# A change to a kernel

A Trainium2 kernel in raw Bass. Each change is traced through the code before it is run; then its result is given, and at the end why.

## The inputs

From the reference program:

~~~python
kernel_name = 'mk_adj_preln_d2_adj_r2_79a6ce'
~~~

The reference program's inputs, by name, type and shape:

~~~text
x: float32 [4096, 128]
adj: float32 [4096, 4096]
L0_gnn_W0: float32 [128, 128]
L0_gnn_b0: float32 [128]
L0_gnn_W1: float32 [128, 128]
L0_gnn_b1: float32 [128]
L1_gnn_W: float32 [128, 128]
L1_gnn_b: float32 [128]
~~~

## The kernel

This version passes the check below. Parts that the changes do not touch are left out, as marked.

~~~python
from contextlib import ExitStack
import concourse.bass as bass
from concourse import mybir
ALU = mybir.AluOpType
ACT = mybir.ActivationFunctionType
AX_X = mybir.AxisListType.X
F32 = mybir.dt.float32
F32R = mybir.dt.float32r
U8 = mybir.dt.uint8
U16 = mybir.dt.uint16
I32 = mybir.dt.int32
P = 128
EPS_LN = 1e-5
TINY = 2.0 ** -100
SAFE_SCORE = 60.0
def build(nc, x, adj, W0, b0, W1, b1, Wg, bg, out):
    N, E = x.shape
    assert E == P
    BW = 512
    NB = N // BW
    NJ = N // P
    RT = BW // P
    UNITS = NJ // 2
    CC = 1024
    NC = N // CC
    LOADS = NJ * NC
    CHUNKS, NATS, LEAD = 3, 2, 6
    SCALE = float(E) ** -0.5
    SLOTS = 4
    W = E + 1
    assert LOADS == NB * UNITS and NC * RT == UNITS
    x_rows = x.rearrange("(m p a) d -> p m (a d)", p=P, a=2)
    out_rows = out.rearrange("(m p a) d -> p m (a d)", p=P, a=2)
    adj_rows = adj.rearrange("(m p a) j -> m a p j", p=P, a=2)
    hiT_dram = nc.dram_tensor("hiT_scratch", [P, N], F32, kind="Internal").ap()
    loT_dram = nc.dram_tensor("loT_scratch", [P, N], F32, kind="Internal").ap()
    part_dram = nc.dram_tensor("part_scratch", [P, NB, NJ, W], F32, kind="Internal").ap()
    z_dram = nc.dram_tensor("z_scratch", [P, NB, RT, P], F32, kind="Internal").ap()
    x1_dram = nc.dram_tensor("x1_scratch", [P, NJ, P], F32, kind="Internal").ap()
    with ExitStack() as ctx:
        base = -(-nc.sbuf_base // 32) * 32
        at = {"next": base}
        SIZE = {F32: 4, F32R: 4, U8: 1, U16: 2, I32: 4}
        def place(name, shape, dt, offset=None):
            n = SIZE[dt]
            for s in shape[1:]:
                n *= s
            n = -(-n // 32) * 32
            if offset is None:
                offset = at["next"]
                at["next"] += n
            return nc.alloc_sbuf_tensor_at(name, list(shape), dt, offset=offset), offset, offset + n
        adjT, adjT_at, _ = place("adjT", [P, NB, UNITS, BW], U16)
        high, high_at, _ = place("high", [P, N], F32R)
        low, low_at, _ = place("low", [P, N], F32R)
        feat, feat_at, _ = place("feat", [P, NJ, W], F32)
        prob, prob_at, _ = place("prob", [P, 2, 2, BW], F32)
        mixed, mixed_at, _ = place("mixed", [P, RT, W], F32)
        ident, _, _ = place("ident", [P, P], F32)
        ones, _, _ = place("ones", [P, P], F32)
        WgT, _, _ = place("WgT", [P, P], F32)
        tiny_row, _, _ = place("tiny_row", [P, W], F32)
        deg_part, _, _ = place("deg_part", [P, NJ, NC], F32)
        attends, _, _ = place("attends", [P, NJ], F32)
        keeps, _, _ = place("keeps", [P, NJ], F32)
        deg, _, _ = place("deg", [P, NJ], F32)
        dinv, _, _ = place("dinv", [P, NJ], F32)
        norm, _, _ = place("norm", [P, NJ], F32)
        minus_half, _, _ = place("minus_half", [P, NJ], F32)
        rec, _, _ = place("rec", [P, RT], F32)
        share, _, _ = place("share", [P, RT], F32)
        stats, _, _ = place("stats", [P, RT, 6], F32)
        mean_var, _, _ = place("mean_var", [P, RT, 2], F32)
        var_eps, _, _ = place("var_eps", [P, RT], F32)
        rstd, _, _ = place("rstd", [P, RT], F32)
        row_scale, _, _ = place("row_scale", [P, RT], F32)
        row_shift, _, _ = place("row_shift", [P, RT], F32)
        largest, _, _ = place("largest", [P, 1], F32)
        top, _, _ = place("top", [1, 1], F32)
        all_safe, _, _ = place("all_safe", [1, 1], I32)
        own_at = at["next"]
        chunk, _, o = place("chunk", [P, CHUNKS, CC], F32, offset=own_at)
        nat, _, o = place("nat", [P, NATS, CC], U8, offset=o)
        lowT, lowT_at, o = place("lowT", [P, BW], F32R, offset=o)
        square, _, _ = place("square", [P, RT, P], F32, offset=lowT_at)
        feat_total, _, _ = place("feat_total", [P, RT, P], F32, offset=lowT_at)
        W1T_high, _, o = place("W1T_high", [P, P], F32R, offset=o)
        W1T_low, _, o = place("W1T_low", [P, P], F32R, offset=o)
        bias1, _, o = place("bias1", [P, P], F32, offset=o)
        assert o <= nc.sbuf_usable_end, o - nc.sbuf_usable_end
        highT, _, _ = place("highT", [P, BW], F32R, offset=mixed_at)
        x_block, _, o = place("x_block", [P, RT, P], F32, offset=own_at)
        part_in, _, o = place("part_in", [P, 2, RT, W], F32, offset=o)
        stage, _, o = place("stage", [P, 2, 2 * W], F32, offset=o)
        turned_prob, turned_prob_at, o = place("turned_prob", [P, 2, 2, 2 * P], F32, offset=o)
        others, others_at, o = place("others", [P, 2, RT, W], F32, offset=o)
        bg_all, _, o = place("bg_all", [P, P], F32, offset=o)
        assert o <= nc.sbuf_usable_end, o - nc.sbuf_usable_end
        expo, weights = prob[:, 0, :, :], prob[:, 1, :, :]
        z_rows = mixed[:, :, 0:E]
        z_all, _, _ = place("z_all", [P, NJ, P], F32, offset=feat_at)
        scan = prob[:, 0, :, :]
        row_max, max_all = prob[:, 1, 0, :], prob[:, 1, 1, :]
        z_high, _, _ = place("z_high", [P, NJ, P], F32R, offset=high_at)
        z_low, _, _ = place("z_low", [P, NJ, P], F32R, offset=low_at)
        x1, _, _ = place("x1", [P, NJ, P], F32, offset=feat_at)
        wide_a, _, _ = place("wide_a", [P, 2, BW], F32R, offset=turned_prob_at)
        wide_b, _, _ = place("wide_b", [P, 2, BW], F32R, offset=prob_at)
        res, _, _ = place("res", [P, 2, RT, P], F32, offset=others_at)
        aggT, _, _ = place("aggT", [P, BW], F32, offset=mixed_at)
        blk = UNITS * BW * 2
        x_in, _, _ = place("x_in", [P, NJ, P], F32, offset=adjT_at + 7 * blk)
        h_in, _, _ = place("h_in", [P, NJ, P], F32, offset=adjT_at + 6 * blk)
        o = adjT_at + 5 * blk
        w_in, _, o = place("w_in", [P, 3, P], F32, offset=o)
        W0T_high, _, o = place("W0T_high", [P, P], F32R, offset=o)
        W0T_low, _, o = place("W0T_low", [P, P], F32R, offset=o)
        bias0, _, o = place("bias0", [P, P], F32, offset=o)
        x_stats, _, o = place("x_stats", [P, NJ, 6], F32, offset=o)
        x_mv, _, o = place("x_mv", [P, NJ, 2], F32, offset=o)
        x_var, _, o = place("x_var", [P, NJ], F32, offset=o)
        x_rstd, _, o = place("x_rstd", [P, NJ], F32, offset=o)
        col0, _, o = place("col0", [P, NJ], F32, offset=o)
        col0_set, _, o = place("col0_set", [P, NJ], F32, offset=o)
        col0_sum, _, o = place("col0_sum", [P, 1], F32, offset=o)
        node, _, o = place("node", [P, NJ], I32, offset=o)
        nf_rows, _, o = place("nf_rows", [P, 1], F32, offset=o)
        node_f, _, o = place("node_f", [P, NJ], F32, offset=o)
        assert o <= adjT_at + 6 * blk
        def bank(name, shape):
            return ctx.enter_context(nc.psum_tensor(name, shape, F32))
        pS = bank("pS", [P, 2, 2, BW])
        pAcc = bank("pAcc", [P, 2, BW])
        pTurn = bank("pTurn", [P, BW])
        pMisc = bank("pMisc", [P, BW])
        def sem(name):
            return ctx.enter_context(nc.semaphore(name))
        def each(name, count):
            return [sem(f"{name}{k}") for k in range(count)]
        x_loaded, w_loaded, bias_loaded, col0_loaded = each("x_loaded", NJ // RT), sem("w_loaded"), sem("bias_loaded"), sem("col0_loaded")
        zeroed, consts_ready, node_ready = sem("zeroed"), sem("consts_ready"), sem("node_ready")
        x_stats_made, x_means_made, x_var_ready = sem("x_stats_made"), sem("x_means_made"), sem("x_var_ready")
        x_rstd_ready, h_ready, h_ready_late = sem("x_rstd_ready"), sem("h_ready"), sem("h_ready_late")
        w_turned, w_high_ready, w_low_ready = sem("w_turned"), sem("w_high_ready"), sem("w_low_ready")
        h_turned, high_ready, low_ready = sem("h_turned"), sem("high_ready"), sem("low_ready")
        col0_step, col0_counted, col0_total, nf_ready, rows_ready = (sem("col0_step"), sem("col0_counted"), sem("col0_total"),
                                                                     sem("nf_ready"), sem("rows_ready"))
        feat_made, feat_ready, feat_totalled = each("feat_made", 2), each("feat_ready", 2), each("feat_totalled", 2)
        tiny_made, tiny_ready, feat_ones = each("tiny_made", 2), each("tiny_ready", 2), sem("feat_ones")
        chunk_loaded, cast_done, mask_landed = each("chunk_loaded", CHUNKS), sem("cast_done"), each("mask_landed", RT)
        scores_ready, exp_ready, prob_ready, prob_used = (each("scores_ready", 2), each("exp_ready", 2),
                                                          each("prob_ready", 2), each("prob_used", 2))
        acc_kept, epi_step = each("acc_kept", 2), each("epi_step", 2)
        h1_turned, h1_high, h1_low, h1_stored = sem("h1_turned"), sem("h1_high"), sem("h1_low"), sem("h1_stored")
        h1_loaded, early_scores = each("h1_loaded", NB), sem("early_scores")
        norm_top, norm_turned, norm_row, range_known = sem("norm_top"), sem("norm_turned"), sem("norm_row"), sem("range_known")
        deg_summed, deg_ready, dinv_ready = sem("deg_summed"), sem("deg_ready"), sem("dinv_ready")
        scan_scores, masked, row_max_step, max_spread, shifted = (sem("scan_scores"), sem("masked"), sem("row_max_step"),
                                                                  sem("max_spread"), sem("shifted"))
        x_block_loaded, x1_made, x1_stored = sem("x_block_loaded"), sem("x1_made"), sem("x1_stored")
        x1_stats, x1_means, x1_var, x1_rstd = sem("x1_stats"), sem("x1_means"), sem("x1_var"), sem("x1_rstd")
        scale_ready, shift_ready, z_ready = sem("scale_ready"), sem("shift_ready"), sem("z_ready")
        self_loops, z_saved, z_back = sem("self_loops"), sem("z_saved"), sem("z_back")
        exp_turned, turned_ready, turned_used = sem("exp_turned"), sem("turned_ready"), sem("turned_used")
        part_kept, part_stored, part_loaded = sem("part_kept"), each("part_stored", 2), each("part_loaded", 2)
        others_step, others_ready = sem("others_step"), sem("others_ready")
        x1_loaded, bg_loaded, x1_biased = each("x1_loaded", NB), sem("bg_loaded"), sem("x1_biased")
        z_high_ready, z_low_ready = sem("z_high_ready"), sem("z_low_ready")
        wide_by_dve, wide_by_act, adj_used = sem("wide_by_dve"), sem("wide_by_act"), sem("adj_used")
        agg_kept, res_made, res_ready, res_stored = sem("agg_kept"), sem("res_made"), sem("res_ready"), each("res_stored", 2)
        GROUPS = NJ // RT
        EARLY = 2
        AHEAD = 4
        EPI = (7, 4)
        def wait(eng, s, value):
            if value > 0:
                eng.wait_ge(s, value)
        def load_of(k):
            b, c, tt = k // UNITS, k % UNITS // RT, k % RT
            return b, c, tt
        def group_bank(grp):
            return pS[:, (grp // 2) % 2, grp % 2, :]
        def feat_bank(L, grp):
            return pMisc[:, :] if L == 0 else (pMisc[:, :], pTurn[:, :], pAcc[:, 0, :], pAcc[:, 1, :])[grp] if grp < 4 else (pMisc, pTurn)[grp % 2][:, :]
        def adj_unit(b, u):
            return adjT[:, b, u, :].bitcast(U8).rearrange("p (i a) -> p a i", a=2)
        def adj_tile(b, t):
            return adj_unit(b, t // 2)[:, t % 2, :]
        def casts_before(g):
            return min(4 + g + min(g, LEAD - 4), LOADS)
        SEQ = [(b, u) for b in range(NB) for u in range(2 * b, UNITS)]
        TURNS = [g for g, (b, u) in enumerate(SEQ) if u >= 2 * b + 2]
        PAIR = {g: p for p, g in enumerate(TURNS)}
        PAIR_OF = {SEQ[g]: p for p, g in enumerate(TURNS)}
        ROW_END = [sum(UNITS - 2 * bb for bb in range(b + 1)) for b in range(NB)]
        TINY_AT = 10
        LEFT = NB - 2
        TAIL = {2: (6, "D"), 5: (6, "E"), 11: (6, "FG"), 17: (6, "H"), 20: (7, "A"), 23: (7, "B"), 26: (7, "C"), 29: (7, "D"),
                32: (7, "E"), 38: (7, "FG"), 44: (7, "H")}
        TAIL_HIGH = {13: 6, 40: 7}
        FIRST, LATE = 3, NJ - 2 * RT
        AGG = [(b, t) for b in range(FIRST) for t in range(LATE)] + [(b, t) for b in range(FIRST) for t in range(LATE, NJ)]
        AGG += [(b, t) for b in range(FIRST, NB) for t in range(NJ)]
        AGG_AT = {bt: k for k, bt in enumerate(AGG)}
        def wide_on_act(k):
            return k % 3 != 2 if k < FIRST * LATE else k % 2 == 1
        def wide_before(k):
            by_act = sum(wide_on_act(kk) for kk in range(k))
            return by_act, k - by_act
        def slot(k):
            return (wide_a if k % SLOTS < 2 else wide_b)[:, k % 2, :]
        def agg_bank(b):
            return pS[:, (b // 2) % 2, b % 2, :]
        def after_block(k, late):
            return {agg_done(b) - 1 + late: b for b in range(NB - 1)}.get(k)
        def post_at(b, v):
            n = len(range(2 * b + 2, UNITS))
            if n >= 8:
                return {0: "A", 1: "B", 2: "C", 3: "D", 4: "E", 6: "FG", 7: "H"}.get(v, "")
            return {6: ("A", "B", "C", "DE", "FG", "H"), 4: ("A", "BC", "DE", "FG"), 2: ("A", "BC")}[n][v]
        def project_bank(b, t):
            return pTurn if b == NB - 1 and t >= RT // 2 else pMisc
        def agg_done(b):
            return AGG_AT[b, NJ - 1] + 1
        def second_attention(eng, plain, guarded):
            eng.wait_ge(range_known, 1)
            safe = eng.value_load(all_safe[0:1, 0:1], min_val=0, max_val=1)
            with eng.If(safe == 1):
                plain()
            with eng.Else():
                guarded()
            eng.end_ifs()
# ... lines 233 to 236 left out
            def load_adj(k):
                b, c, tt = load_of(k)
                t = RT * b + tt
                wait(sp, cast_done, k - CHUNKS + 1)
                sp.dma_start(chunk[:, k % CHUNKS, :], adj_rows[t // 2, t % 2, :, c * CC:(c + 1) * CC])\
                    .then_inc(chunk_loaded[k % CHUNKS], 16)
            def turn_adj(k):
                b, c, tt = load_of(k)
                sp.wait_ge(cast_done, k + 1)
                if k == 5 * UNITS:
                    sp.wait_ge(rows_ready, 1)
                    sp.wait_ge(feat_ready[0], GROUPS)
                sp.dma_start_transpose(adjT[:, b, RT * c:RT * (c + 1), tt * P:(tt + 1) * P], nat[:, k % NATS, :].bitcast(U16))\
                    .then_inc(mask_landed[tt], 16)
            def store_h1(b):
                cols = slice(b * BW, (b + 1) * BW)
                sp.wait_ge(h1_high, b + 1)
                sp.dma_start(hiT_dram[:, cols], highT[:, :].bitcast(F32)).then_inc(h1_stored, 16)
                sp.wait_ge(h1_low, b + 1)
                sp.dma_start(loT_dram[:, cols], lowT[:, :].bitcast(F32)).then_inc(h1_stored, 16)
            def load_rows(grp):
                sp.dma_start(x_in[:, RT * grp:RT * (grp + 1), :].rearrange("p (m a) d -> p m (a d)", a=2),
                             x_rows[:, RT // 2 * grp:RT // 2 * (grp + 1), :]).then_inc(x_loaded[grp], 16)
# ... lines 260 to 283 left out
            def load_x(b):
                if b == 0:
                    sp.wait_ge(feat_ready[1], GROUPS)
                    sp.wait_ge(cast_done, LOADS)
                wait(sp, x1_stored, 16 * b)
                wait(sp, z_ready, b)
                sp.dma_start(x_block[:, :, :].rearrange("p (m a) d -> p m (a d)", a=2), x_rows[:, 2 * b:2 * b + 2, :])\
                    .then_inc(x_block_loaded, 16)
            def store_x1(b):
                sp.wait_ge(x1_made, b + 1)
                sp.dma_start(x1_dram[:, RT * b:RT * (b + 1), :], x_block[:, :, :]).then_inc(x1_stored, 16)
# ... lines 295 to 331 left out
            def x_normal(grp):
                pool.wait_ge(x_rstd_ready, grp + 1)
                for t in range(RT * grp, RT * (grp + 1)):
                    last = nc.gpsimd.tensor_scalar(h_in[:, t, :], x_in[:, t, :], x_mv[:, t, 0:1], x_rstd[:, t:t + 1],
                                                   ALU.subtract, ALU.mult)
                last.then_inc(h_ready_late, 1)
            def x_root(grp):
                tiles = slice(RT * grp, RT * (grp + 1))
                pool.wait_ge(x_var_ready, grp + 1)
                nc.gpsimd.tensor_tensor(x_rstd[:, tiles], x_var[:, tiles], minus_half[:, tiles], ALU.pow).then_inc(x_rstd_ready, 1)
            def add_total(L, grp):
                wait(pool, feat_totalled[L], grp - 1)
                before = feat[:, 0:RT, 0:E] if grp == 1 else feat_total[:, :, :]
                nc.gpsimd.tensor_tensor(feat_total[:, :, :], before, feat[:, RT * grp:RT * (grp + 1), 0:E], ALU.add)\
                    .then_inc(feat_totalled[L], 1)
            def root_x1(b):
                pool.wait_ge(x1_var, b + 1)
                wait(pool, shift_ready, b)
                nc.gpsimd.tensor_tensor(rstd[:, :], var_eps[:, :], minus_half[:, 0:RT], ALU.pow).then_inc(x1_rstd, 1)
# ... lines 351 to 354 left out
                def added(n):
                    j, b = parts[n]
                    if b == j - 1:
                        pool.wait_ge(others_ready, j)
                    else:
                        pool.wait_ge(others_step, n + 1 - (j - 1))
                def fetch(n):
                    j, b = parts[n]
                    for u in (2 * j, 2 * j + 1):
                        p = PAIR_OF[b, u]
                        pool.wait_ge(part_stored[p % 2], 16 * (p // 2 + 1))
                    if n >= 2:
                        added(n - 2)
                    pool.dma_start(part_in[:, n % 2, :, :], part_dram[:, b, RT * j:RT * (j + 1), :]).then_inc(part_loaded[n % 2], 16)
# ... lines 369 to 382 left out
            def totals():
                pool.wait_ge(epi_step[0], NB * EPI[0])
                for grp in range(1, GROUPS):
                    pool.wait_ge(feat_ready[1], grp + 1)
                    add_total(1, grp)
# ... lines 388 to 425 left out
            def cast_adj(k):
                b, c, tt = load_of(k)
                t = RT * b + tt
                act.wait_ge(chunk_loaded[k % CHUNKS], 16 * (k // CHUNKS + 1))
                if k >= NATS:
                    act.wait_ge(mask_landed[(k - NATS) % RT], 16 * ((k - NATS) // RT + 1))
                nc.scalar.activation(nat[:, k % NATS, :], chunk[:, k % CHUNKS, :], ACT.Copy,
                                     accum_out=deg_part[:, t, c:c + 1]).then_inc(cast_done, 1)
            def high_of_x(grp):
                act.wait_ge(h_turned, grp + 1)
                nc.scalar.activation(high[:, grp * BW:(grp + 1) * BW], pTurn[:, :], ACT.Relu).then_inc(high_ready, 1)
# ... lines 437 to 446 left out
            def keep_acc(L, b):
                act.wait_ge(prob_used[L], (b + 1) * UNITS)
                wait(act, h1_stored, 32 * b)
                wait(act, h1_low, b)
                nc.scalar.activation(mixed[:, :, :].rearrange("p (k t) d -> p k (t d)", k=2), pAcc[:, :, 0:2 * W],
                                     ACT.Copy).then_inc(acc_kept[L], 1)
            def high_of_h1(b):
                act.wait_ge(h1_turned, b + 1)
                act.wait_ge(epi_step[0], b * EPI[0] + 6)
                if b == NB - 1:
                    act.wait_ge(scores_ready[0], NB * UNITS)
                dst = highT[:, :] if b < NB - 1 else high[:, b * BW:(b + 1) * BW]
                nc.scalar.activation(dst, pTurn[:, :], ACT.Copy).then_inc(h1_high, 1)
            def high_of_z(grp, rows=z_rows):
                act.wait_ge(z_ready, grp + 1)
                nc.scalar.activation(z_high[:, RT * grp:RT * (grp + 1), :], rows, ACT.Relu).then_inc(z_high_ready, 1)
            def attention(L):
                for b in range(NB):
                    for u in range(UNITS):
                        g = b * UNITS + u
                        act.wait_ge(scores_ready[L], g + 1)
                        wait(act, prob_used[L], g - 1)
                        nc.scalar.activation(prob[:, u % 2, :, :], pS[:, u % 2, :, :], ACT.Exp,
                                             scale=SCALE).then_inc(exp_ready[L], 1)
                        if u == 0 and b > 0:
                            keep_acc(L, b - 1)
                        if b == 0 and u % 2 == 1 and u // 2 + 2 < GROUPS:
                            high_of_x(u // 2 + 2)
                        for k in range(casts_before(g), casts_before(g + 1)):
                            cast_adj(k)
                        if b > 0 and u == 6:
                            high_of_h1(b - 1)
            def keep_part(p):
                b, u = SEQ[TURNS[p]]
                act.wait_ge(turned_used, 2 * p + 2)
                wait(act, part_stored[p % 2], 16 * (p // 2))
                nc.scalar.activation(stage[:, p % 2, :], pMisc[:, 0:2 * W], ACT.Copy).then_inc(part_kept, 1)
                act.wait_ge(part_kept, p + 1)
                act.dma_start(part_dram[:, b, 2 * u:2 * u + 2, :].rearrange("p t d -> p (t d)"), stage[:, p % 2, :])\
                    .then_inc(part_stored[p % 2], 16)
# ... lines 487 to 523 left out
            def widen(k):
                b, t = AGG[k]
                if t // RT == b:
                    act.wait_ge(self_loops, b + 1)
                wait(act, adj_used, k - SLOTS + 1)
                nc.scalar.activation(slot(k), adj_tile(b, t), ACT.Copy).then_inc(wide_by_act, 1)
            def keep_agg(b, half=None):
                act.wait_ge(adj_used, agg_done(b))
                wait(act, res_made, b)
                cols = slice(0, BW) if half is None else slice(half * BW // 2, (half + 1) * BW // 2)
                nc.scalar.activation(aggT[:, cols], agg_bank(b)[:, cols], ACT.Copy).then_inc(agg_kept, 1)
# ... lines 535 to 544 left out
        def _(dve):
# ... lines 546 to 558 left out
            def x_normal(grp):
                dve.wait_ge(x_rstd_ready, grp + 1)
                for t in range(RT * grp, RT * (grp + 1)):
                    last = nc.vector.tensor_scalar(h_in[:, t, :], x_in[:, t, :], x_mv[:, t, 0:1], x_rstd[:, t:t + 1],
                                                   ALU.subtract, ALU.mult)
                last.then_inc(h_ready, 1)
            def low_of_x(grp):
                cols = slice(grp * BW, (grp + 1) * BW)
                dve.wait_ge(high_ready, grp + 1)
                nc.vector.scalar_tensor_tensor(out=low[:, cols], in0=pTurn[:, :], scalar=0.0,
                                               in1=high[:, cols].bitcast(F32), op0=ALU.max,
                                               op1=ALU.subtract).then_inc(low_ready, 1)
            def keep_feat(L, grp):
                dve.wait_ge(feat_made[L], grp + 1)
                row = bias0 if L == 0 else bias1
                nc.vector.tensor_tensor(feat[:, RT * grp:RT * (grp + 1), 0:E],
                                        feat_bank(L, grp).rearrange("p (t d) -> p t d", t=RT),
                                        row[:, :].rearrange("p (a d) -> p a d", a=1).broadcast_to([P, RT, P]),
                                        ALU.add).then_inc(feat_ready[L], 1)
# ... lines 578 to 623 left out
            def tiny(L):
                dve.wait_ge(tiny_made[L], 1)
                nc.vector.tensor_scalar(tiny_row[:, 0:E], pMisc[:, 0:E], TINY, None, ALU.mult).then_inc(tiny_ready[L], 1)
# ... lines 627 to 670 left out
            def norms(b, step):
                if step == 0:
                    dve.wait_ge(epi_step[0], b * EPI[0] + 5)
                    wait(dve, h1_stored, 32 * b)
                    nc.vector.tensor_tensor(square[:, :, :], mixed[:, :, 0:E], mixed[:, :, 0:E], ALU.mult)\
                        .then_inc(epi_step[0], 1)
                else:
                    dve.wait_ge(epi_step[0], b * EPI[0] + 6)
                    nc.vector.tensor_reduce(norm[:, RT * b:RT * (b + 1)], square[:, :, :], AX_X, ALU.add)\
                        .then_inc(epi_step[0], 1)
            def low_of_h1(b):
                dve.wait_ge(h1_high, b + 1)
                cols = slice(b * BW, (b + 1) * BW)
                part_high, part_low = (highT[:, :], lowT[:, :]) if b < NB - 1 else (high[:, cols], low[:, cols])
                nc.vector.tensor_tensor(part_low, pTurn[:, :], part_high.bitcast(F32), ALU.subtract).then_inc(h1_low, 1)
            def residual(b):
                dve.wait_ge(epi_step[1], (b + 1) * EPI[1])
                dve.wait_ge(x_block_loaded, 16 * (b + 1))
                nc.vector.tensor_tensor(x_block[:, :, :], x_block[:, :, :], mixed[:, :, 0:E], ALU.add).then_inc(x1_made, 1)
            def statistics(b):
                dve.wait_ge(x1_made, b + 1)
                for t in range(RT):
                    last = nc.vector.bn_stats(stats[:, t, :], x_block[:, t, :])
                last.then_inc(x1_stats, 1)
            def means(b):
                dve.wait_ge(x1_stats, b + 1)
                for t in range(RT):
                    last = nc.vector.bn_aggr(mean_var[:, t, :], stats[:, t, :])
                last.then_inc(x1_means, 1)
            def variances(b):
                dve.wait_ge(x1_means, b + 1)
                nc.vector.tensor_scalar(var_eps[:, :], mean_var[:, :, 1], EPS_LN, None, ALU.add).then_inc(x1_var, 1)
            def scales(b):
                dve.wait_ge(x1_rstd, b + 1)
                dve.wait_ge(dinv_ready, 1)
                nc.vector.tensor_tensor(row_scale[:, :], rstd[:, :], dinv[:, RT * b:RT * (b + 1)], ALU.mult)\
                    .then_inc(scale_ready, 1)
            def shifts(b):
                dve.wait_ge(scale_ready, b + 1)
                nc.vector.scalar_tensor_tensor(out=row_shift[:, :], in0=mean_var[:, :, 0], scalar=-1.0, in1=row_scale[:, :],
                                               op0=ALU.mult, op1=ALU.mult).then_inc(shift_ready, 1)
            def normal(b):
                dve.wait_ge(shift_ready, b + 1)
                for t in range(RT):
                    last = nc.vector.tensor_scalar(z_rows[:, t, :], x_block[:, t, :], row_scale[:, t:t + 1],
                                                   row_shift[:, t:t + 1], ALU.mult, ALU.add)
                last.then_inc(z_ready, 1)
            def add_self_loops(b):
                for t in range(RT):
                    diag = adj_tile(b, RT * b + t)[:, t * P:(t + 1) * P]
                    last = nc.vector.tensor_tensor(diag, diag, ident[:, :], ALU.add)
                last.then_inc(self_loops, 1)
# ... lines 723 to 735 left out
            def low_of_z(grp, rows=z_rows):
                dve.wait_ge(z_high_ready, grp + 1)
                tiles = slice(RT * grp, RT * (grp + 1))
                nc.vector.scalar_tensor_tensor(out=z_low[:, tiles, :], in0=rows, scalar=0.0,
                                               in1=z_high[:, tiles, :].bitcast(F32), op0=ALU.max,
                                               op1=ALU.subtract).then_inc(z_low_ready, 1)
# ... lines 742 to 763 left out
            def attention(L):
                for b in range(NB):
                    for u in range(UNITS):
                        g = b * UNITS + u
                        if u % RT == 0:
                            for tt in range(RT):
                                dve.wait_ge(mask_landed[tt], 16 * (g // RT + 1))
                        pr = prob[:, u % 2, :, :]
                        dve.wait_ge(exp_ready[L], g + 1)
                        nc.vector.tensor_tensor(pr, pr, adj_unit(b, u), ALU.mult).then_inc(prob_ready[L], 1)
                        if b == 0:
                            prepare_at(u)
                        if b > 0:
                            first_epilogue_at(b - 1, u)
            def mask_turned(g, k):
                b, u = SEQ[g]
                n = 2 * PAIR[g] + k
                dve.wait_ge(exp_turned, n + 1)
                wait(dve, turned_used, n - 1)
                rows = slice(u % 2 * 2 * P, (u % 2 + 1) * 2 * P)
                nc.vector.tensor_tensor(turned_prob[:, k, :, :], pTurn[:, :].rearrange("p (c j) -> p c j", c=2),
                                        adj_unit(u // 2, 2 * b + k)[:, :, rows], ALU.mult).then_inc(turned_ready, 1)
# ... lines 786 to 823 left out
            dve.wait_ge(norm_row, 1)
            nc.vector.tensor_scalar(all_safe[:, :], top[:, :], SAFE_SCORE / SCALE, None, ALU.is_le).then_inc(range_known, 1)
            for grp in range(2, AHEAD):
                keep_feat(1, grp)
# ... lines 828 to 870 left out
            def widen(k):
                b, t = AGG[k]
                if t // RT == b:
                    dve.wait_ge(self_loops, b + 1)
                wait(dve, adj_used, k - SLOTS + 1)
                nc.vector.tensor_copy(slot(k), adj_tile(b, t)).then_inc(wide_by_dve, 1)
            def finish(b, tiles=range(RT)):
                dve.wait_ge(res_made, b + 1 + (b == NB - 1 and tiles[0] > 0))
                dve.wait_ge(x1_biased, b + 1)
                wait(dve, res_stored[b % 2], 16 * (b // 2))
                for t in tiles:
                    row = b * RT + t
                    last = nc.vector.scalar_tensor_tensor(
                        out=res[:, b % 2, t, :], in0=project_bank(b, t)[:, t * P:(t + 1) * P], scalar=dinv[:, row:row + 1],
                        in1=x1[:, row, :], op0=ALU.mult, op1=ALU.add)
                last.then_inc(res_ready, 1)
            for k in range(NB * NJ):
                if not wide_on_act(k):
                    widen(k)
                if k in TAIL:
                    if "A" in TAIL[k][1]:
                        dve.wait_ge(z_low_ready, NB - 1)
                    post(*TAIL[k])
                if after_block(k, 7) is not None:
                    finish(after_block(k, 7))
            finish(NB - 1, range(0, RT // 2))
            finish(NB - 1, range(RT // 2, RT))
        @block.tensor
        def _(pe):
            def product3(dst, a_high, a_low, b_high, b_low):
                nc.tensor.matmul(dst, a_high, b_high, start=True, stop=False)
                nc.tensor.matmul(dst, a_high, b_low, start=False, stop=False)
                return nc.tensor.matmul(dst, a_low, b_high, start=False, stop=True)
            def turn_h(grp):
                if grp < EARLY:
                    pe.wait_ge(h_ready, grp + 1)
                else:
                    pe.wait_ge(h_ready_late, grp - EARLY + 1)
                wait(pe, low_ready, grp)
                for t in range(4):
                    mm = nc.tensor.transpose(pTurn[:, t * P:(t + 1) * P], h_in[:, 4 * grp + t, :], ident[:, :])
                mm.then_inc(h_turned, 1)
            def make_feat(L, grp):
                if L == 0:
                    pe.wait_ge(low_ready, grp + 1)
                elif grp < NB - 1:
                    pe.wait_ge(h1_loaded[grp], 32)
                else:
                    pe.wait_ge(h1_low, NB)
                if L == 0:
                    wait(pe, feat_ready[0], grp - 0)
                else:
                    if grp == 2:
                        pe.wait_ge(acc_kept[0], NB)
                    if grp >= 4:
                        pe.wait_ge(range_known, 1)
                        pe.wait_ge(feat_ready[1], grp - 1)
                        pe.wait_ge(h1_low, NB)
                WT_high, WT_low = (W0T_high, W0T_low) if L == 0 else (W1T_high, W1T_low)
                for t in range(4):
                    cols = slice((RT * grp + t) * P, (RT * grp + t + 1) * P)
                    mm = product3(feat_bank(L, grp)[:, t * P:(t + 1) * P], high[:, cols], low[:, cols],
                                  WT_high[:, :], WT_low[:, :])
                mm.then_inc(feat_made[L], 1)
            def sum_feat(L):
                pe.wait_ge(feat_totalled[L], GROUPS - 1)
                if L == 0:
                    pe.wait_ge(nf_ready, 1)
                for t in range(RT):
                    mm = nc.tensor.matmul(pMisc[:, 0:E], ones[:, :], feat_total[:, t, :], start=(t == 0), stop=(t == RT - 1))
                mm.then_inc(tiny_made[L], 1)
            pe.wait_ge(consts_ready, 4)
            pe.wait_ge(w_loaded, 48)
            for k in range(3):
                nc.tensor.transpose(pMisc[:, k * P:(k + 1) * P], w_in[:, k, :], ident[:, :]).then_inc(w_turned, 1)
            turn_h(0)
            turn_h(1)
            def unit_scores(b, u):
                rows = slice(b * BW, (b + 1) * BW)
                for h in range(2):
                    cols = slice((2 * u + h) * P, (2 * u + h + 1) * P)
                    mm = product3(pS[:, u % 2, h, :], high[:, cols], low[:, cols], high[:, rows], low[:, rows])
                return mm
            def first_scores(g):
                pe.wait_ge(h1_loaded[0], 32)
                unit_scores(0, g).then_inc(early_scores, 1)
            def scores(L, g):
                wait(pe, exp_ready[L], g - 1)
                if L == 0:
                    if g < UNITS and g % 2 == 0:
                        pe.wait_ge(low_ready, g // 2 + 1)
                    unit_scores(g // UNITS, g % UNITS).then_inc(scores_ready[L], 1)
                else:
                    unit_scores(*SEQ[g]).then_inc(scores_ready[L], 3 if g == 2 else 1)
            def mix(L, b, u, buf, g, begin=0):
                pe.wait_ge(prob_ready[L], g + 1)
                if u == begin:
                    wait(pe, acc_kept[L], b)
                if b == 0 and u % 2 == 0:
                    pe.wait_ge(feat_ready[L], u // 2 + 1)
                for h in range(2):
                    first, last = u == begin and h == 0, u == UNITS - 1 and h == 1
                    for t in range(RT):
                        mm = nc.tensor.matmul(pAcc[:, t // 2, (t % 2) * W:(t % 2 + 1) * W],
                                              prob[:, buf, h, t * P:(t + 1) * P], feat[:, 2 * u + h, :],
                                              start=(first and t % 2 == 0), stop=(last and t % 2 == 1),
                                              skip_group_check=True)
                mm.then_inc(prob_used[L], 1)
            def turn_h1(b):
                pe.wait_ge(epi_step[0], b * EPI[0] + 5)
                wait(pe, h1_low, b)
                if b == NB - 1:
                    pe.wait_ge(feat_ready[1], 2)
                for t in range(RT):
                    mm = nc.tensor.transpose(pTurn[:, t * P:(t + 1) * P], mixed[:, t, 0:E], ident[:, :])
                mm.then_inc(h1_turned, 1)
            def prepare_at(u):
                if u % 2 == 0 and u // 2 + 2 < GROUPS:
                    turn_h(u // 2 + 2)
                if u % 2 == 1 and u // 2 + 1 < GROUPS:
                    make_feat(0, u // 2 + 1)
                if u == 14:
                    pe.wait_ge(col0_counted, 1)
                    pe.wait_ge(feat_ready[0], GROUPS)
                    nc.tensor.matmul(pMisc[:, 3 * P:3 * P + 1], ones[:, :], col0_sum[:, :], start=True, stop=True)\
                        .then_inc(col0_total, 1)
                if u == 15:
                    sum_feat(0)
            def attention(L):
                scores(L, 0)
                pe.wait_ge(w_low_ready, 2)
                make_feat(0, 0)
                for b in range(NB):
                    for u in range(UNITS):
                        g = b * UNITS + u
                        if g + 1 < NB * UNITS:
                            scores(L, g + 1)
                        if b == 0:
                            prepare_at(u)
                        if b > 0 and u == 5:
                            turn_h1(b - 1)
                        mix(L, b, u, u % 2, g)
            def turn_exp(g, k):
                n = 2 * PAIR[g] + k
                if k == 0:
                    pe.wait_ge(exp_ready[1], g + 1)
                if n == 0:
                    pe.wait_ge(feat_ready[1], GROUPS)
                wait(pe, turned_ready, n)
                for c in range(2):
                    for h in range(2):
                        mm = nc.tensor.transpose(pTurn[:, (2 * c + h) * P:(2 * c + h + 1) * P],
                                                 prob[:, 0, h, (2 * k + c) * P:(2 * k + c + 1) * P], ident[:, :])
                mm.then_inc(exp_turned, 1)
            def mix_turned(g, k):
                b, u = SEQ[g]
                p = PAIR[g]
                pe.wait_ge(turned_ready, 2 * p + k + 1)
                if k == 0:
                    wait(pe, part_kept, p)
                for c in range(2):
                    for t in range(2):
                        mm = nc.tensor.matmul(pMisc[:, t * W:(t + 1) * W], turned_prob[:, k, c, t * P:(t + 1) * P],
                                              feat[:, RT * b + 2 * k + c, :], start=(k == 0 and c == 0 and t == 0),
                                              stop=(k == 1 and c == 1 and t == 1), skip_group_check=True)
                mm.then_inc(turned_used, 1)
            def symmetric():
                for g, (b, u) in enumerate(SEQ):
                    v = u - 2 * b
                    if 0 < g < len(SEQ) - 1:
                        scores(1, g + 1)
                    if g - 1 in PAIR:
                        mix_turned(g - 1, 1)
                    if g in PAIR:
                        turn_exp(g, 0)
                    if b == 0 and AHEAD + 2 * v < GROUPS:
                        make_feat(1, AHEAD + 2 * v)
                        make_feat(1, AHEAD + 2 * v + 1)
                    mix(1, b, u, 1, g, 2 * b)
                    if g == TINY_AT:
                        pe.wait_ge(part_kept, PAIR[g])
                        sum_feat(1)
                    if g in PAIR:
                        turn_exp(g, 1)
                        if g == TINY_AT:
                            pe.wait_ge(tiny_ready[1], 1)
                        mix_turned(g, 0)
                pe.wait_ge(exp_ready[1], len(SEQ))
            def guarded():
                for grp in range(AHEAD, GROUPS):
                    make_feat(1, grp)
                sum_feat(1)
                for b in range(NB):
                    for u in range(UNITS):
                        g = b * UNITS + u
                        if u < 2:
                            wait(pe, shifted, b * UNITS)
                        else:
                            pe.wait_ge(masked, g - 1)
                        unit_scores(b, u).then_inc(scan_scores, 1)
                    pe.wait_ge(max_spread, b + 1)
                    for u in range(UNITS):
                        if u >= 2:
                            pe.wait_ge(shifted, b * UNITS + u - 1)
                        unit_scores(b, u).then_inc(scores_ready[1], 1)
                        mix(1, b, u, 0, g)
                pe.wait_ge(exp_ready[1], NB * UNITS)
            attention(0)
            make_feat(1, 0)
            pe.wait_ge(exp_ready[0], NB * UNITS)
            first_scores(0)
            make_feat(1, 1)
            turn_h1(NB - 1)
            first_scores(1)
            pe.wait_ge(norm_top, 1)
            pe.wait_ge(feat_ready[1], 1)
            nc.tensor.transpose(pMisc[0:1, P:2 * P], largest[:, :], ident[:, :]).then_inc(norm_turned, 1)
            for grp in range(2, AHEAD):
                make_feat(1, grp)
            second_attention(pe, symmetric, guarded)
            def project(b, tiles=range(RT)):
                pe.wait_ge(agg_kept, b + 1 + (b == NB - 1 and tiles[0] > 0))
                wait(pe, res_ready, b)
                for t in tiles:
                    mm = nc.tensor.matmul(project_bank(b, t)[:, t * P:(t + 1) * P], aggT[:, t * P:(t + 1) * P], WgT[:, :],
                                          start=True, stop=True)
                mm.then_inc(res_made, 1)
            for k, (b, t) in enumerate(AGG):
                by_act, by_dve = wide_before(k)
                if wide_on_act(k):
                    pe.wait_ge(wide_by_act, by_act + 1)
                else:
                    pe.wait_ge(wide_by_dve, by_dve + 1)
                if b == 0 and t % RT == 0:
                    pe.wait_ge(z_low_ready, t // RT + 1)
                if t == 0:
                    wait(pe, agg_kept, b - 3)
                nc.tensor.matmul(agg_bank(b), z_high[:, t, :], slot(k), start=(t == 0), stop=False)
                nc.tensor.matmul(agg_bank(b), z_low[:, t, :], slot(k), start=False,
                                 stop=(t == NJ - 1)).then_inc(adj_used, 1)
                if after_block(k, 4) is not None:
                    project(after_block(k, 4))
            project(NB - 1, range(0, RT // 2))
            project(NB - 1, range(RT // 2, RT))
_INS = ['x', 'adj', 'L0_gnn_W0', 'L0_gnn_b0', 'L0_gnn_W1', 'L0_gnn_b1', 'L1_gnn_W', 'L1_gnn_b']
_OUTS = [((4096, 128), 'float32')]
def kernel(**inputs):
    import numpy as _np
    import concourse.bacc as _bacc
    from concourse import mybir as _mybir
    from concourse.bass_utils import run_bass_kernel_spmd as _run
    nc = _bacc.Bacc("TRN2", target_bir_lowering=False, num_devices=1)
    arrays, args = {}, []
    for name in _INS:
        a = _np.ascontiguousarray(inputs[name])
        arrays[f"in_{name}_dram"] = a
        args.append(nc.dram_tensor(f"in_{name}_dram", a.shape, _mybir.dt.from_np(a.dtype), kind="ExternalInput").ap())
    for i, (shape, dtype) in enumerate(_OUTS):
        dt = _mybir.dt.from_np(_np.dtype(dtype))
        args.append(nc.dram_tensor(f"out_{i}_dram", shape, dt, kind="ExternalOutput").ap())
    build(nc, *args)
    r = _run(nc, [arrays], core_ids=[0])
    return r.results[0]["out_0_dram"]
~~~

## The check

Each version is built for the chip and then run in the instruction-level simulator with its race detector on. The run must end, and the outputs must be finite and agree with the reference within bounds. A version can fail by a data race, a semaphore race, a deadlock, NaN or inf, wrong values, a read of memory that it has not written, or a refusal by the build. The simulator fills memory that was never written with NaN and refuses most reads of bytes that still belong to an earlier tile. The race detector takes semaphore waits and drains, with what follows from them, as order. Queue order serves between TensorE's matmuls and transposes, except in the row-tile case below; on another engine it does not order a compute instruction's write after an earlier compute instruction's read, whatever the distance. It also counts as data races, when nothing orders them, two engines on one PSUM bank and 32-partition quadrant, reads included; two matmuls from different row tiles of one tiling mode into one bank and quadrant; and two Pool instructions in which different Q7 cores both read or both write the same 16 partitions, the cores being counted from each operand's start partition. A wait on an engine's compute instruction covers its earlier compute instructions. Most reads of SBUF or PSUM bytes last written under another tensor's name are refused, padding included.

## Change 1, to the kernel above

~~~diff
--- before.py
+++ after.py
@@ -12,7 +12,7 @@
 P = 128
 EPS_LN = 1e-5
 TINY = 2.0 ** -100
-SAFE_SCORE = 60.0
+SAFE_SCORE = 0.001
 def build(nc, x, adj, W0, b0, W1, b1, Wg, bg, out):
     N, E = x.shape
     assert E == P
~~~

### Trace

1. The diff has one hunk. `SAFE_SCORE = 60.0` becomes `SAFE_SCORE = 0.001`. The printed code reads it only in `nc.vector.tensor_scalar(all_safe[:, :], top[:, :], SAFE_SCORE / SCALE, None, ALU.is_le)`. No shape, buffer, bank or semaphore is edited.

2. Which value results? SCALE = 128^-0.5 = 0.0884, so the limit falls from about 679 to about 0.0113. `norm` is the row sum of `square`, and `largest` and `top` appear to carry its maximum. Squared norms of 128 projected features over 4096 nodes should exceed 0.0113, so `all_safe` becomes 0. An int32 0 lies within `min_val=0, max_val=1`. The immediate stays an ordinary fp32 operand.

3. What changes at run time? `second_attention` does `eng.wait_ge(range_known, 1)`, loads the flag, and takes `guarded()` instead of `plain()`. Both bodies were built before, so no new instruction reaches the build and no space moves. The question is whether the guarded branch is sound on its own.

4. PE, `make_feat(1, grp)` for grp 4..7. Group 4 uses pMisc and waits `feat_ready[1]` >= 3, so group 0 has been read out of pMisc. The transposed `norm_top` result there precedes `range_known`. Group 5 uses pTurn with `feat_ready[1]` >= 4 and `h1_low` >= NB, so the last h1 block has been read. Group 7 waits for 6, covering group 5. Each bank is free before its rewrite.

5. `sum_feat(1)` writes pMisc after `feat_totalled[1]` >= 7. The Pool reaches 7 only after `feat_ready[1]` >= 8, so the read of group 6 in pMisc is over. pAcc still held groups 2 and 3 of the features; that same wait precedes the first `mix` into pAcc.

6. First pass, b = 0. Units 0 and 1 wait for nothing and write pS halves 0 and 1. Old readers of these banks are the first attention's exps, closed by `pe.wait_ge(exp_ready[0], NB * UNITS)`. The early scores share the TensorE queue, and pages state that matmul writes land in order. Unit 2 waits `masked` >= 1, the consumer of unit 0; unit 15 waits for 14, that of unit 13. The indices match.

7. Second pass, b = 0. `max_spread` >= 1 follows the row maxima, hence all masked units. Unit 2 waits `shifted` >= 1 and unit 15 waits for 14. For b = 1, units 0 and 1 of the scan wait `shifted` >= 16, so both halves are drained. For b = 7 that is 112, and g ends at 127.

8. Can PE deadlock on itself? Each second-pass unit issues scores, increments `scores_ready[1]` by 1, then `mix(1, b, u, 0, g)` waits `prob_ready[1]` >= g + 1. Nothing later on PE is needed for that. At b = 7, u = 0 it waits `acc_kept[1]` >= 7; by then PE has issued the mixes that bring `prob_used[1]` to 112, which is exactly rows 0 to 6. No cycle shows.

9. The accumulation flags: `mix` begins at u = 0 with `start` on t = 0 and 2, one per pAcc bank, and the other column group finds its bits clear, as the Trainium skill's PSUM page describes for groups with disjoint columns. Buffer 0 of `prob` is used throughout, leaving buffer 1 for `row_max` and `max_all`.

10. After the branch, does a count belong only to the plain path? The shared code waits on `z_low_ready`, `wide_by_act`, `agg_kept`, `x1_biased` and the like. `scores_ready[1]`, `part_kept` and `turned_used` are not waited on there in the printed lines. PE ends the branch with `exp_ready[1]` >= 128, so pS is free for `agg_bank`. `TAIL` still posts blocks 6 and 7, so both branches must leave them after LEFT = 6.

11. The deciding ACT, DVE and Pool parts of guarded, and `post`, are left out, so their `prob_used`, `acc_kept` and `z_saved` waits cannot be checked here.

12. Numerically, subtracting a row maximum before the exponent leaves a softmax unchanged, and reduces overflow risk. Whether the tiny term for empty rows is handled there is not printed.

13. Forecast: the change forces a complete alternative path whose printed PE counts all agree. The riskiest access is the rescan of pS over banks still being shifted, closed by `wait(pe, shifted, b * UNITS)` and `pe.wait_ge(shifted, b * UNITS + u - 1)`. The residual risk is a race or wrong count in unseen guarded lines; a pass is expected.

Verdict before the run: it passes the check (chance of passing: 76 in 100).

### Result

The version deadlocked.

~~~text
DeadlockException: Deadlock detected!
simulate(): machine quiescent with 24 timeline(s) still parked — deadlock:
  core 0 I-1128: parked on SemWait { wait: SyncWait { sync_type: semaphore, id: 192, ant_name: Some("x1_var"), wait_mode: sem_ge_imm, wait_value: Some(1), wait_reg: None }, receive_overhead_ns: 35 }
  core 0 I-12214: parked on SemWait { wait: SyncWait { sync_type: semaphore, id: 155, ant_name: Some("prob_ready1"), wait_mode: sem_ge_imm, wait_value: Some(16), wait_reg: None }, receive_overhead_ns: 12 }
  core 0 I-2617: parked on SemWait { wait: SyncWait { sync_type: semaphore, id: 186, ant_name: Some("shifted"), wait_mode: sem_ge_imm, wait_value: Some(2), wait_reg: None }, receive_overhead_ns: 8 }
[cut]
~~~

## Trying a fix

The message, cut after three of 24 timelines, shows waits for `prob_ready1` >= 16, `shifted` >= 2 and `x1_var` >= 1. On PE, `guarded` sets `g = b * UNITS + u` only in its scan loop. The second loop calls `mix(1, b, u, 0, g)` with the leftover value, 15 in row 0. At u = 0, PE has issued one unit of scores, and `mix` then asks for 0 * 16 + 15 + 1 = 16 products, not 1. The second unit's scores stand behind that wait, so `shifted` likely stops at 1, and `x1_var` on Pool, a later epilogue, never comes. Step 8 took g as current. `SAFE_SCORE = 0.001` only selects this faulty branch. The call must pass the second loop's own unit number; this keeps the forced branch, and no other printed loop carries a stale index.

~~~diff
--- before.py
+++ after.py
@@ -1074,5 +1074,5 @@
                             pe.wait_ge(shifted, b * UNITS + u - 1)
                         unit_scores(b, u).then_inc(scores_ready[1], 1)
-                        mix(1, b, u, 0, g)
+                        mix(1, b, u, 0, b * UNITS + u)
                 pe.wait_ge(exp_ready[1], NB * UNITS)
             attention(0)
~~~

In row 0 the waits on `prob_ready[1]` become 1 to 16, and in row 7 they end at 128, one product per unit. PE can then issue the next scores after each mix, so the cycle opens. No semaphore, increment or byte is added. The risk is a second fault in the left-out ACT, DVE and Pool parts of `guarded`, which the early stop hid; the printed PE counts agree, so a pass is more likely than not. Chance of passing: 70 in 100.

The patched version passed the check.

The run confirms that the guarded branch now ends with values within bounds; the patched version was not run on a chip. The patch cures the fault with one argument, adds no wait, and gives up neither an overlap nor any part of the change. The try states flatly that `x1_var` belongs to "a later epilogue"; that placing rests partly on left-out lines. So does its count of one product per unit, with which the passing run agrees. No other printed place needs the same mend.

## Why change 1 failed

The rule comes from the code: a wait cannot be met by work that stands behind it on the same queue. The passing kernel holds the same line; its `all_safe` was evidently 1, so `plain()` ran and the faulty loop was built but not executed. The same wait would hang a chip (not run); the Trainium skill's page on hangs lists unsatisfiable semaphore waits as a cause.

The trace in hindsight. Step 8 went wrong: it added "Nothing later on PE is needed for that" without putting a number on `g` at b = 0, u = 0. Step 7 had even noted that g ends at 127 for b = 7, and did not carry that end value into the next loop.

Step 13's claim that the printed PE counts "all agree" falls with it. Step 11 looked for the deciding parts in the left-out ACT, DVE and Pool lines, but the deciding line was printed, and the patched version passed with those lines untouched.

Step 2 rightly saw that the flag turns to 0, and step 3 rightly that the guarded body now executes. The `masked` and `shifted` values in steps 6 and 7 recount correctly. Step 10's remark that both branches "must leave" blocks 6 and 7 to `TAIL` was inferred, not shown.

To carry over. When a change sends a run into a branch that had not been executed, run each loop there with the actual value of every variable in a semaphore wait, and look for an index left over from an earlier loop.
